# A change to a kernel

A Trainium2 kernel in raw Bass. Each change is traced through the code before it is run; then its result is given, and at the end why.

## The inputs

From the reference program:

~~~python
kernel_name = 'mk_adaln_d1_jaxref_r4_3fa73c'
~~~

The reference program's inputs, by name, type and shape:

~~~text
L0_attn_h_t: float32 [4, 1024, 256]
L0_attn_W_DQ: float32 [256, 32]
L0_attn_b_DQ: float32 [32]
L0_attn_W_UQ: float32 [32, 1024]
L0_attn_b_UQ: float32 [1024]
L0_attn_W_DKV: float32 [256, 32]
L0_attn_b_DKV: float32 [32]
L0_attn_W_UK: float32 [32, 1024]
L0_attn_b_UK: float32 [1024]
L0_attn_W_UV: float32 [32, 1024]
L0_attn_b_UV: float32 [1024]
L0_attn_W_QR: float32 [32, 256]
L0_attn_b_QR: float32 [256]
L0_attn_W_KR: float32 [256, 32]
L0_attn_b_KR: float32 [32]
L0_attn_W_O: float32 [1024, 256]
L0_attn_b_O: float32 [256]
L0_ffn_router_w: float32 [8, 256]
L0_ffn_w1: float32 [8, 256, 1024]
L0_ffn_b1: float32 [8, 1024]
L0_ffn_w2: float32 [8, 1024, 256]
L0_ffn_b2: float32 [8, 256]
L0_c: float32 [4, 256]
L0_wmod: float32 [256, 1536]
~~~

## The kernel

This version passes the check below. Parts that the changes do not touch are left out, as marked.

~~~python
from contextlib import ExitStack
import numpy as np
import concourse.bass as bass
from concourse import mybir
fp32 = mybir.dt.float32
fp16 = mybir.dt.float16
bf16 = mybir.dt.bfloat16
i32 = mybir.dt.int32
u32 = mybir.dt.uint32
ALU = mybir.AluOpType
ACT = mybir.ActivationFunctionType
AX = mybir.AxisListType
P = 128
B, S, D = 4, 1024, 256
H, DK, DC, DR = 8, 128, 32, 32
E, F = 8, 1024
N = B * S
CAP = -(-3 * N // (2 * E))
KD = D // P
ST = S // P
NT = N // P
SLOTS = E * CAP
ET = CAP // P
FT = F // P
HALF = 512
LR = DC + DR
QROWS = 3 * DC + 2
SCALE = float(DK + DR) ** -0.5
# ... lines 29 to 42 stand in the diff
    kept_gates = nc.dram_tensor("kept_gates", [B, 4 * D], fp32).ap()
    ctx = ExitStack()
    with ctx:
        def sem(name):
            return ctx.enter_context(nc.semaphore(name))
        def sb(scope, name, shape, dt=fp32):
            return scope.enter_context(nc.sbuf_tensor(name, shape, dt))
        def ps(scope, name, shape, dt=fp32):
            return scope.enter_context(nc.psum_tensor(name, shape, dt))
        ident = sb(ctx, "ident", [P, P])
        ident16 = sb(ctx, "ident16", [P, P], fp16)
        upto16 = sb(ctx, "upto16", [P, P], fp16)
        ones16 = sb(ctx, "ones16", [P, P], fp16)
        mod = sb(ctx, "mod", [P, B, 4, D])
        GA, SB_, CB, GB = range(4)
        proj = sb(ctx, "proj", [P, KD, D])
        attn_bias = sb(ctx, "attn_bias", [P, D])
        cols = sb(ctx, "cols", [P, 96])
        b1T = cols[:, 0:64].rearrange("p (e f) -> p e f", e=E)
        rwT = cols[:, 64:80].rearrange("p (e k) -> p k e", e=E)
        rev = sb(ctx, "rev", [P, E])
# ... lines 64 to 72 stand in the diff
            eng.wait_ge(const_v, 1)
            for sm, value in waits:
                eng.wait_ge(sm, value)
        inner = ExitStack()
        KA = sb(inner, "KA", [P, N], fp16)
        CQ = sb(inner, "CQ", [QROWS + 1, 2, N], fp16)
        KX = sb(inner, "KX", [QROWS + 1, KRING, S], fp16)
        VV = sb(inner, "VV", [P, NT, VP], fp16)
        V32 = sb(inner, "V32", [P, NT, DC + 1])
# ... lines 82 to 85 left out
        projb = latents.enter_context(nc.sbuf_tensor("projb", [P, B, KD, D], fp32, side="right"))
        one = ExitStack()
        GROUP = 4
        NG = NT // GROUP
        xs = x1
        wk = sb(one, "wk", [P, KD, P])
        wq = sb(one, "wq", [P, KD, 3 * DC])
        bk = sb(one, "bk", [P, 1])
        bq = sb(one, "bq", [3 * DC, 1])
        uq = sb(one, "uq", [QROWS, H * DK])
        qr = sb(one, "qr", [QROWS, H, DR])
        ukv = sb(one, "ukv", [2 * DC, H * DK])
        rows = sb(one, "rows", [96, P])
# ... lines 99 to 105 stand in the diff
        shift_row = sb(one, "shift_row", [B, 2 * D])
        gate_row = sb(one, "gate_row", [B, 4, D])
        shiftT = sb(one, "shiftT", [P, 4, B])
# ... lines 109 to 115 stand in the diff
        rstd = sb(one, "rstd", [P, NT])
        nmr = sb(one, "nmr", [P, NT])
        xn = sb(one, "xn", [P, 4, GROUP, D])
        hT = sb(one, "hT", [P, 2, KD, S])
        sign = sb(one, "sign", [B, 2, D])
        size = sb(one, "size", [B, 2, D])
        gbias = sb(one, "gbias", [P, D])
        t_ps = [ps(one, f"t_ps{n}", [P, HALF]) for n in range(3)]
# ... lines 124 to 132 left out
        const_p = sem("const_p")
# ... lines 134 to 158 left out
        SHIFT, COLUMNS, GATES, UQ, UKV, PROJ, BIAS, FOLD, SIDE = 0, 1, 2, 4, 6, 7, 9, 10, 12
        GATE_STEPS = 5
        with nc.Block() as block:
            @block.sync
            def _(sp):
# ... lines 164 to 186 left out
                    load_x(g)
                sp.wait_ge(gate_steps, GATE_STEPS)
                sp.dma_start(kept_gates, gate_row[:].rearrange("b m d -> b (m d)")).then_inc(gates_kept, 16)
# ... lines 190 to 200 stand in the diff
                    ac.dma_start(dst, src).then_inc(sm, 16)
                load(rows[80:88, :], c.rearrange("b (k p) -> (b k) p", p=P), rows_in)
                load(rows[88:96, :], b_UV.rearrange("(h d) -> h d", d=DK), rows_in)
# ... lines 204 to 255 left out
            def _(pool):
                nc.gpsimd.memset(ident[:], 0.0).then_inc(const_p, 1)
                nc.gpsimd.memset(ident16[:], 0.0).then_inc(const_p, 1)
                nc.gpsimd.memset(upto16[:], 1.0).then_inc(const_p, 1)
                pool.wait_ge(const_p, 3)
                for m in (ident, ident16):
                    nc.gpsimd.affine_select(out=m[:], in_=m[:], compare_op=ALU.not_equal, fill=1.0, base=0,
                                            pattern=[[-1, P]], channel_multiplier=1).then_inc(const_p, 1)
                nc.gpsimd.affine_select(out=upto16[:], in_=upto16[:], compare_op=ALU.is_ge, fill=0.0, base=0,
                                        pattern=[[1, P]], channel_multiplier=-1).then_inc(const_p, 1)
# ... lines 266 to 271 stand in the diff
                def power(g):
# ... lines 273 to 303 stand in the diff
                        nc.vector.bn_stats(stats[:, n, :], xs[:, n, :]).then_inc(ln_v, 1)
                    v.wait_ge(ln_v, g * (2 * GROUP) + GROUP)
                    for n in range(GROUP * g, GROUP * (g + 1)):
                        nc.vector.bn_aggr(mv[:, n, :], stats[:, n, :]).then_inc(ln_v, 1)
                    v.wait_ge(ln_v, (g + 1) * (2 * GROUP))
                    at = slice(g * GROUP, (g + 1) * GROUP)
                    nc.vector.tensor_scalar(vare[:, at], mv[:, at, 1], EPS, None, ALU.add).then_inc(ln_var, 1)
                def shift_of(g):
                    at = slice(g * GROUP, (g + 1) * GROUP)
                    v.wait_ge(ln_rstd, g + 1)
                    nc.vector.scalar_tensor_tensor(nmr[:, at], mv[:, at, 0], -1.0, rstd[:, at], ALU.mult, ALU.mult).then_inc(ln_shift, 1)
                def side_out(n):
                    v.wait_ge(side_ready, n + 1)
                    bank = t_ps[2]
                    if n == SHIFT:
                        nc.vector.tensor_copy(shift_row[:], bank[0:B, :]).then_inc(side_done, 1)
                    elif n == COLUMNS:
                        nc.vector.tensor_copy(shiftT[:, 0:2, :], bank[:, 0:2 * B].rearrange("p (m b) -> p m b", b=B)).then_inc(shift_done, 1)
# ... lines 322 to 354 left out
                def keys_low(b):
                    at = slice(b * S, (b + 1) * S)
# ... lines 357 to 359 left out
                def queries_low(b):
                    at = slice(b * S, (b + 1) * S)
# ... lines 362 to 364 left out
                def take_values(b):
                    v.wait_ge(v_ready, b + 1)
                    tiles = slice(b * ST, (b + 1) * ST)
# ... lines 368 to 406 left out
                nc.vector.tensor_copy(bvrep[:], cols[:, 88:96].unsqueeze(2).broadcast_to([P, H, P])).then_inc(cols_done, 1)
# ... lines 408 to 412 left out
                take_values(0)
                spread(6)
                v.wait_ge(const_p, 9)
# ... lines 416 to 421 stand in the diff
                side_out(PROJ)
                side_out(PROJ + 1)
                shift_of(7)
# ... lines 425 to 440 left out
            def _(te):
                mm = nc.tensor.matmul
                def turn(g):
                    te.wait_ge(ln_xn, GROUP * g + GROUP)
                    for k in range(KD):
# ... lines 446 to 449 left out
                        for t in range(GROUP):
                            last = nc.tensor.transpose(t_ps[k][:, t * P:(t + 1) * P],
                                                       xn[:, g % 4, t, k * P:(k + 1) * P], ident[:])
                        last.then_inc(xT_ready, 1)
                def latent(b, which):
# ... lines 455 to 459 left out
                    for g in range(2):
                        if which == 0:
                            te.wait_ge(hT_ready, 4 * b + 2 * g + 2)
                        for k in range(KD):
                            last = mm(o[0:m, g * HALF:(g + 1) * HALF], w[:, k, :], hT[:, b % 2, k, g * HALF:(g + 1) * HALF],
                                      start=k == 0, stop=k == KD - 1)
                    last.then_inc(kq_ready, 1)
                def values(b):
# ... lines 468 to 470 left out
                    for t in range(ST):
                        last = nc.tensor.transpose(v_ps[:, t, :], KA[:, b * S + t * P:b * S + (t + 1) * P], ident16[:])
                    last.then_inc(v_ready, 1)
                def side(n):
# ... lines 475 to 483 left out
                    if n == COLUMNS:
                        for m in range(4):
                            last = nc.tensor.transpose(bank[:, m * B:(m + 1) * B], shift_row[:, m * P:(m + 1) * P], ident[0:B, 0:B])
                    elif n < UQ:
                        c = 0 if n == SHIFT else n - GATES + 1
                        for k in range(KD):
                            last = mm(bank[0:B, :], silc[:, :, k], wm[:, k, c * HALF:(c + 1) * HALF], start=k == 0, stop=k == KD - 1)
                    elif n < UKV:
                        for h in range(4):
                            last = nc.tensor.transpose(bank[:, h * P:h * P + QROWS], uq[:, (4 * (n - UQ) + h) * DK:(4 * (n - UQ) + h + 1) * DK],
                                                       ident[0:QROWS, 0:QROWS])
                    elif n == UKV:
                        for h in range(H):
                            last = nc.tensor.transpose(bank[:, h * 2 * DC:(h + 1) * 2 * DC], ukv[:, h * DK:(h + 1) * DK],
                                                       ident[0:2 * DC, 0:2 * DC])
                    elif n >= FOLD:
                        for i in range(4):
                            h = 4 * (n - FOLD) + i
                            at = slice(i * P, i * P + QROWS)
                            for r in (0, LR):
                                mm(bank[r:r + DC, at], ukvT[:, h, 0:DC], uqT[:, h, 0:QROWS], start=True, stop=True)
                                last = mm(bank[r + DC:r + LR, at], qr[:, h, :], ident[0:QROWS, 0:QROWS], start=True, stop=True)
# ... lines 506 to 553 left out
        o_n = latents.enter_context(nc.sbuf_tensor("o_n", [P, NT, D], fp32, side="right"))
# ... lines 555 to 599 left out
        with nc.Block() as block:
# ... lines 601 to 718 left out
            def _(v):
# ... lines 720 to 730 left out
                def keys_low(n, f):
                    v.wait_ge(kh_done, 2 * n + f + 1)
                    at = KX[LR:QROWS - 1, n % KRING, f * HALF:(f + 1) * HALF]
# ... lines 734 to 753 left out
        four = ExitStack()
# ... lines 755 to 759 left out
        w2l = sb(four, "w2l", [P, 2, FT, D], fp16)
# ... lines 761 to 764 left out
        w1_high = sem("w1_high")
        w2_high = sem("w2_high")
        w1_low = sem("w1_low")
# ... lines 768 to 777 stand in the diff
        mv3 = sb(three, "mv3", [P, NT, 2])
        var3 = sb(three, "var3", [P, NT])
        rstd3 = sb(three, "rstd3", [P, NT])
        top = sb(three, "top", [P, ST])
        below = sb(three, "below", [P, ST, E])
        ex = sb(three, "ex", [P, ST, E])
        ranked = sb(three, "ranked", [P, ST, E])
        best = sb(three, "best", [P, ST])
        onehot = sb(three, "onehot", [P, ST, E], fp16)
        seen = sb(three, "seen", [P, E])
        earlier = sb(three, "earlier", [P, E], fp16)
        picked = sb(three, "picked", [P, ST, E])
        pos = sb(three, "pos", [P, ST])
        start_of = sb(three, "start_of", [P, ST])
        kept = sb(three, "kept", [P, ST])
# ... lines 793 to 803 stand in the diff
        x1_done = sem("x1_done")
        stat3 = sem("stat3")
        mean3 = sem("mean3")
# ... lines 807 to 809 left out
        divided = sem("divided")
        modulated = sem("modulated")
        turned = sem("turned")
        turned_out = sem("turned_out")
        logits = sem("logits")
# ... lines 815 to 848 stand in the diff
                sp.dma_start(w2f[:], w2_e[1]).then_inc(w2_in, 16)
            @block.scalar
            def _(ac):
                def stage_heads(n):
                    ac.wait_ge(o_turned, n + 1)
                    if n >= 2:
                        ac.wait_ge(projected, n - 1)
                    nc.scalar.activation(stage[:, n % 2, :, :], oT_ps[n % 2][:], ACT.Copy).then_inc(staged, 1)
# ... lines 857 to 863 stand in the diff
                        ac.wait_ge(logits, n - 1)
                    nc.scalar.activation(hsT[:, n % 2, :, :], tr_ps[n % 2][:], ACT.Copy).then_inc(turned_out, 1)
                def exponentials(b):
                    ac.wait_ge(route, b * NROUTE + R_BELOW)
                    if b:
                        ac.wait_ge(route, (b - 1) * NROUTE + R_TOTAL)
                    nc.scalar.activation(ex[:], below[:], ACT.Exp).then_inc(exps3, 1)
                def weight(n):
                    b = n // ST
                    ac.wait_ge(route, b * NROUTE + R_GATE)
                    if b >= 2:
                        ac.wait_ge(gates_out[b % 2], 16)
                    nc.scalar.activation(gb_row[:, b % 2, n % ST, :], mod[:, b, GB, :], ACT.Copy,
                                         scale=gate_of[:, n:n + 1]).then_inc(weighted, 1)
                stage_heads(0)
                for g, j, n in rounds():
                    if n + 1 < NT:
                        stage_heads(n + 1)
                    if 0 <= n - TURN_LAG - 1 < NT:
                        take_turned(n - TURN_LAG - 1)
                    if 0 <= n - SCALE_LAG < NT:
# ... lines 885 to 893 stand in the diff
                ac.wait_ge(w2_in, 16)
                nc.scalar.activation(w2h[:, 0], w2f[:], ACT.Copy).then_inc(w2_high, 1)
            @block.gpsimd
            def _(pool):
                def power(g):
                    at = slice(g * GROUP, (g + 1) * GROUP)
                    pool.wait_ge(var3_done, g + 1)
# ... lines 901 to 929 stand in the diff
                def residual(n):
                    v.wait_ge(projected, n + 1)
                    V.tensor_tensor(x1[:, n, :], a_ps[n % 2][:, 0:D], x1[:, n, :], ALU.add).then_inc(x1_done, 1)
                def spread(n):
                    v.wait_ge(x1_done, n + 1)
                    V.bn_stats(st3[:, n, :], x1[:, n, :]).then_inc(stat3, 1)
                def moments(n):
                    v.wait_ge(stat3, n + 1)
                    V.bn_aggr(mv3[:, n, :], st3[:, n, :]).then_inc(mean3, 1)
                def variances(g):
                    at = slice(g * GROUP, (g + 1) * GROUP)
                    v.wait_ge(mean3, (g + 1) * GROUP)
# ... lines 942 to 948 stand in the diff
                rev_w = rev[:].unsqueeze(1).broadcast_to([P, ST, E])
                first_w = first_slot[:].unsqueeze(1).broadcast_to([P, ST, E])
                def choose(b):
                    lg_ps = lp_ps[b % 2][:, 0, :, :]
                    at = b * NROUTE
                    v.wait_ge(logits, (b + 1) * ST)
                    V.tensor_reduce(top[:], lg_ps, AX.X, ALU.max).then_inc(route, 1)
                    if b:
                        v.wait_ge(exps3, b)
                    v.wait_ge(route, at + 1)
                    V.tensor_tensor(below[:], lg_ps, wide(top[:]), ALU.subtract).then_inc(route, 1)
                    v.wait_ge(route, at + 2)
                    V.scalar_tensor_tensor(ranked[:], below[:], 0.0, rev_w, ALU.is_equal, ALU.mult).then_inc(route, 1)
                    v.wait_ge(route, at + 3)
                    V.tensor_reduce(best[:], ranked[:], AX.X, ALU.max).then_inc(route, 1)
# ... lines 964 to 971 left out
                def place(b):
                    at = b * NROUTE + 7
                    tiles = slice(b * ST, (b + 1) * ST)
                    v.wait_ge(pos_ready, b + 1)
                    V.tensor_tensor(picked[:], lp_ps[b % 2][:, 1, :, :], onehot[:], ALU.mult).then_inc(route, 1)
                    V.tensor_reduce(seen[:], onehot[:].rearrange("p t e -> p e t"), AX.X, ALU.add).then_inc(route, 1)
                    v.wait_ge(route, at + 1)
                    V.tensor_reduce(pos[:], picked[:], AX.X, ALU.add).then_inc(route, 1)
                    v.wait_ge(route, at + 2)
                    if b:
                        V.tensor_tensor(earlier[:], earlier[:], seen[:], ALU.add).then_inc(route, 1)
                    else:
                        V.tensor_copy(earlier[:], seen[:]).then_inc(route, 1)
                    v.wait_ge(route, at + 3)
                    V.tensor_scalar(kept[:], pos[:], float(CAP), None, ALU.is_le).then_inc(route, 1)
                    V.tensor_tensor(slot_f[:], pos[:], start_of[:], ALU.add).then_inc(route, 1)
                    v.wait_ge(exps3, b + 1)
                    V.tensor_reduce(total[:], ex[:], AX.X, ALU.add).then_inc(route, 1)
                    v.wait_ge(route, at + 6)
                    V.scalar_tensor_tensor(moved[:], slot_f[:], trash[:], kept[:], ALU.subtract, ALU.mult).then_inc(route, 1)
# ... lines 992 to 998 stand in the diff
                    if 0 < n <= NT:
                        moments(n - 1)
# ... lines 1001 to 1003 left out
                    if n < NT:
                        spread(n)
                    if j == 1 and routed_at(g) is not None:
# ... lines 1007 to 1012 stand in the diff
                V.tensor_tensor(w2l[:, 0], w2f[:], w2h[:, 0], ALU.subtract).then_inc(w2_low, 1)
            @block.tensor
            def _(te):
                mm = nc.tensor.matmul
                def turn_heads(n):
                    if n >= 2:
                        te.wait_ge(staged, n - 1)
                    for k in range(KD):
                        last = nc.tensor.transpose(oT_ps[n % 2][:, k, :], o_n[:, n, k * P:(k + 1) * P], ident[:])
                    last.then_inc(o_turned, 1)
                def project(n):
# ... lines 1024 to 1026 left out
                    for a in range(KD):
                        last = mm(a_ps[n % 2][:, 0:D], stage[:, n % 2, a, :], projb[:, n // ST, a, :], start=a == 0, stop=a == KD - 1)
                    last.then_inc(projected, 1)
                def turn(n):
                    te.wait_ge(modulated, n + 1)
# ... lines 1032 to 1044 stand in the diff
                def positions(b):
                    te.wait_ge(route, b * NROUTE + R_ONEHOT)
                    pos_ps = lp_ps[b % 2][:, 1, :, :]
                    flat = pos_ps.rearrange("p t e -> p (t e)")
                    mm(flat, upto16[:], onehot[:].rearrange("p t e -> p (t e)"), start=True, stop=False)
                    if b:
                        mm(pos_ps, ones16[:], earlier[:].unsqueeze(1).broadcast_to([P, ST, E]), start=False, stop=False)
                    for t in range(ST - 1):
# ... lines 1053 to 1058 stand in the diff
                    if n + 2 < NT:
                        turn_heads(n + 2)
                    if n < NT:
                        project(n)
                    if 0 <= n - TURN_LAG - 2 < NT:
                        route_logits(n - TURN_LAG - 2)
                    if 0 <= n - TURN_LAG < NT:
# ... lines 1066 to 1076 stand in the diff
        act_h = sb(four, "act_h", [P, FT, CAP], fp16)
        act_l = sb(four, "act_l", [P, FT, CAP], fp16)
        tb = sb(four, "tb", [P, ET, 2 * D])
        yo = sb(four, "yo", [P, ET, D])
        NW = CAP // 2
        TURNS = KD * ET // 4
        xt_ps = [ps(four, f"xt_ps{n}", [P, HALF]) for n in range(2)]
# ... lines 1084 to 1090 stand in the diff
        up_ready = sem("up_ready")
        gelu_done = sem("gelu_done")
        act_high = sem("act_high")
        act_low = sem("act_low")
        y_ready = sem("y_ready")
        y_based = sem("y_based")
        y_gated = sem("y_gated")
        y_whole = sem("y_whole")
# ... lines 1099 to 1138 stand in the diff
                    nc.gpsimd.indirect_dma_start(
                        out=tb[:, s, :], out_offset=None, in_=tbuf,
                        in_offset=bass.IndirectOffsetOnAxis(ap=who(e, s), axis=0),
                        bounds_check=N - 1, oob_is_err=False).then_inc(gathered, 16)
                def send(e, s):
                    pool.wait_ge(y_whole, ET * e + s + 1)
                    nc.gpsimd.indirect_dma_start(
                        out=out_rows, out_offset=bass.IndirectOffsetOnAxis(ap=who(e, s), axis=0),
                        in_=yo[:, s, :], in_offset=None,
                        bounds_check=N - 1, oob_is_err=False).then_inc(returned[s], 16)
                nc.gpsimd.memset(tb[:], 0.0).then_inc(tb_clear, 1)
                pool.wait_ge(tb_clear, 1)
                pool.wait_ge(tokens_out, 16 * 2 * B)
# ... lines 1152 to 1160 stand in the diff
            def _(ac):
                def rows_high(e, r):
                    ac.wait_ge(xt_ready, TURNS * e + r + 1)
                    nc.scalar.activation(xh[:, e % 2, r * HALF:(r + 1) * HALF], xt_ps[(TURNS * e + r) % 2][:],
                                         ACT.Copy).then_inc(xh_done, 1)
# ... lines 1166 to 1173 left out
                def high(e, f):
                    i = FT * e + f
                    if e:
                        ac.wait_ge(y_ready, ET * e)
                    ac.wait_ge(gelu_done, i + 1)
                    nc.scalar.activation(act_h[:, f, :], act_f[:, i % 3, :], ACT.Copy).then_inc(act_high, 1)
                def up_weights_high(e):
                    ac.wait_ge(w1_in, 16 * (e + 1))
                    nc.scalar.activation(w1h[:, e % 2], w1f[:], ACT.Copy).then_inc(w1_high, 1)
                def down_weights_high(e):
                    ac.wait_ge(w2_in, 16 * (e + 1))
                    nc.scalar.activation(w2h[:, e % 2], w2f[:], ACT.Copy).then_inc(w2_high, 1)
                for r in range(TURNS):
                    rows_high(0, r)
                for e in range(E):
                    gelu(e, 0)
                    for f in range(1, FT):
                        gelu(e, f)
                        high(e, f - 1)
                        if e == 0 and f == 4:
                            up_weights_high(1)
                    high(e, FT - 1)
                    if e + 1 < E:
                        for r in range(TURNS):
# ... lines 1198 to 1202 left out
            def _(v):
                V = nc.vector
                def rows_low(e, r):
                    at = slice(r * HALF, (r + 1) * HALF)
                    v.wait_ge(xh_done, TURNS * e + r + 1)
# ... lines 1208 to 1219 left out
                def base(e, s):
# ... lines 1221 to 1226 left out
                    V.tensor_tensor(yo[:, s, :], y_ps[s % 2][:, 0:D], b2w[:, e % 2, :], ALU.add).then_inc(y_based, 1)
                def gate(e, s):
                    i = ET * e + s
                    if s == 0:
                        v.wait_ge(gathered, 16 * ET * (e + 1))
                    v.wait_ge(y_based, i + 1)
                    V.tensor_tensor(yo[:, s, :], yo[:, s, :], tb[:, s, D:2 * D], ALU.mult).then_inc(y_gated, 1)
                def whole(e, s):
                    i = ET * e + s
                    v.wait_ge(y_gated, i + 1)
                    V.tensor_tensor(yo[:, s, :], yo[:, s, :], tb[:, s, 0:D], ALU.add).then_inc(y_whole, 1)
                for r in range(TURNS):
                    rows_low(0, r)
                for e in range(E):
                    for f in range(FT):
                        low(e, f)
                        if f == (1 if e else 4) and e + 1 < E:
                            up_weights_low(e + 1)
                    if e + 1 < E:
                        rows_low(e + 1, 0)
                        rows_low(e + 1, 1)
                    for s in range(ET):
                        base(e, s)
# ... lines 1250 to 1254 left out
                        whole(e, s)
            @block.tensor
            def _(te):
# ... lines 1258 to 1270 stand in the diff
                    if f == 0:
                        te.wait_ge(xl_done, TURNS * (e + 1))
                        te.wait_ge(w1_low, e + 1)
                    if i >= 2:
                        te.wait_ge(gelu_done, i - 1)
                    for w, x, c in ((w1h, xh, 0), (w1h, xl, 1), (w1l, xh, 2)):
                        for k in range(KD):
                            for n in range(2):
                                last = mm(g_ps4[i % 2][:, n, 0:NW], w[:, u, k, f * P:(f + 1) * P],
                                          x[:, u, k * CAP + n * NW:k * CAP + (n + 1) * NW],
                                          start=c == 0 and k == 0, stop=c == 2 and k == KD - 1)
                    last.then_inc(up_ready, 1)
                def down(e, s):
# ... lines 1284 to 1288 left out
                    for f in range(FT):
                        if s == 0:
                            te.wait_ge(act_low, FT * e + f + 1)
                        for x, w, c in ((act_h, w2h, 0), (act_h, w2l, 1), (act_l, w2h, 2)):
                            last = mm(y_ps[s % 2][:, 0:D], x[:, f, s * P:(s + 1) * P], w[:, u, f, :],
# ... lines 1294 to 1325 left out
~~~

## The check

Each version is built for the chip and then run in the instruction-level simulator with its race detector on. The run must end, and the outputs must be finite and agree with the reference within bounds. A version can fail by a data race, a semaphore race, a deadlock, NaN or inf, wrong values, a read of memory that it has not written, or a refusal by the build. The simulator fills memory that was never written with NaN and refuses most reads of bytes that still belong to an earlier tile. The race detector takes semaphore waits and drains, with what follows from them, as order. Queue order serves between TensorE's matmuls and transposes, except in the row-tile case below; on another engine it does not order a compute instruction's write after an earlier compute instruction's read, whatever the distance. It also counts as data races, when nothing orders them, two engines on one PSUM bank and 32-partition quadrant, reads included; two matmuls from different row tiles of one tiling mode into one bank and quadrant; and two Pool instructions in which different Q7 cores both read or both write the same 16 partitions, the cores being counted from each operand's start partition. A wait on an engine's compute instruction covers its earlier compute instructions. Most reads of SBUF or PSUM bytes last written under another tensor's name are refused, padding included.

## Change 1, to the kernel above

~~~diff
--- before.py
+++ after.py
@@ -29,14 +29,14 @@
 EPS = 1e-5
 VC = 2 * DC + 1
 VP = 2 * DC + 2
-ROW = D + 4
-NOBODY = 1 << 20
+BLOCKS = E * ET
 KRING = 4
 def adaln_block(nc, h_t, W_DQ, b_DQ, W_UQ, b_UQ, W_DKV, b_DKV, W_UK, b_UK, W_UV, b_UV, W_QR, b_QR,
                 W_KR, b_KR, W_O, b_O, router_w, w1, b1, w2, b2, c, wmod, out):
     x_tiles = h_t.rearrange("b (t p) d -> p (b t) d", p=P)
     out_tiles = out.rearrange("b (t p) d -> p (b t) d", p=P)
-    xbuf = nc.dram_tensor("xbuf", [SLOTS + P, ROW], fp32).ap()
+    token_rows = nc.dram_tensor("token_rows", [N, D], fp32).ap()
+    token_tiles = token_rows.rearrange("(t p) d -> p t d", p=P)
     tbuf = nc.dram_tensor("tbuf", [N, 2 * D], fp32).ap()
     tbuf_tiles = tbuf.rearrange("(t p) d -> p t d", p=P)
     out_rows = out.rearrange("b s d -> (b s) d")
@@ -64,9 +64,11 @@
         first_slot = sb(ctx, "first_slot", [P, E])
         trash = sb(ctx, "trash", [P, 1])
         minus_half = sb(ctx, "minus_half", [P, ST])
+        lane_of = sb(ctx, "lane_of", [P, P])
+        block_of = sb(ctx, "block_of", [P, BLOCKS])
+        token_parts = sb(ctx, "token_parts", [P, 2, NT], i32)
         x1 = sb(ctx, "x1", [P, NT, D])
         gate_of = sb(ctx, "gate_of", [P, NT])
-        zeroed = sem("zeroed")
         const_v = sem("const_v")
         def wait_apart(eng, *waits):
             waits = [(sm, value if isinstance(value, int) else eng.compute_val(value)) for sm, value in waits]
@@ -99,7 +101,7 @@
         wo = sb(one, "wo", [DK, H, D])
         bo = sb(one, "bo", [1, D])
         wm = sb(one, "wm", [P, KD, 6 * D])
-        iota_i = sb(one, "iota_i", [P, 2 * E + 1], i32)
+        iota_i = sb(one, "iota_i", [P, 2 * E + 1 + P + BLOCKS], i32)
         silc = sb(one, "silc", [P, B, KD])
         bvrep = sb(one, "bvrep", [P, H, P])
         onesrow = sb(one, "onesrow", [1, P])
@@ -109,7 +111,6 @@
         uqT = sb(one, "uqT", [P, H, P])
         ukvT = sb(one, "ukvT", [P, H, 2 * DC])
         G = sb(one, "G", [P, H, QROWS])
-        zeros = sb(one, "zeros", [P, 7, ROW])
         stats = sb(one, "stats", [P, NT, 6])
         mv = sb(one, "mv", [P, NT, 2])
         vare = sb(one, "vare", [P, NT])
@@ -190,11 +191,6 @@
                 sp.wait_ge(gates_kept, 16)
                 sp.dma_start(mod[:].rearrange("p b m d -> p (b m d)"),
                              kept_gates.rearrange("(a b) n -> a (b n)", a=1).broadcast_to([P, B * 4 * D])).then_inc(mod_in, 16)
-                sp.wait_ge(const_v, 3)
-                for n in range((SLOTS + P) // (7 * P)):
-                    sp.dma_start(xbuf[n * 7 * P:(n + 1) * 7 * P, :].rearrange("(p r) d -> p (r d)", p=P),
-                                 zeros[:].rearrange("p r d -> p (r d)")).then_inc(zeroed, 16)
-                sp.wait_ge(zeroed, 16 * ((SLOTS + P) // (7 * P)))
             @block.scalar
             def _(ac):
                 def load(dst, src, sm):
@@ -266,6 +262,11 @@
                 nc.gpsimd.iota(iota_i[:, 0:E], pattern=[[-1, E]], base=E, channel_multiplier=0).then_inc(const_p, 1)
                 nc.gpsimd.iota(iota_i[:, E:2 * E], pattern=[[CAP, E]], base=-1, channel_multiplier=0).then_inc(const_p, 1)
                 nc.gpsimd.iota(iota_i[:, 2 * E:2 * E + 1], pattern=[[0, 1]], base=SLOTS, channel_multiplier=1).then_inc(const_p, 1)
+                nc.gpsimd.iota(iota_i[:, 2 * E + 1:2 * E + 1 + P], pattern=[[1, P]], base=0, channel_multiplier=0).then_inc(const_p, 1)
+                nc.gpsimd.iota(iota_i[:, 2 * E + 1 + P:2 * E + 1 + P + BLOCKS], pattern=[[1, BLOCKS]], base=0,
+                               channel_multiplier=0).then_inc(const_p, 1)
+                nc.gpsimd.iota(token_parts[:, 0, :], pattern=[[P, NT]], base=-N, channel_multiplier=0).then_inc(const_p, 1)
+                nc.gpsimd.iota(token_parts[:, 1, :], pattern=[[0, NT]], base=0, channel_multiplier=1).then_inc(const_p, 1)
                 def fill(n, dst, value):
                     pool.wait_ge(const_p, n)
                     nc.gpsimd.memset(dst, value).then_inc(const_p, 1)
@@ -273,31 +274,28 @@
                     at = slice(g * GROUP, (g + 1) * GROUP)
                     pool.wait_ge(ln_var, g + 1)
                     nc.gpsimd.tensor_tensor(rstd[:, at], vare[:, at], minus_half[:, 0:GROUP], ALU.pow).then_inc(ln_rstd, 1)
-                fill(9, ones16[:], 1.0)
-                fill(10, onesrow[:], 1.0)
-                fill(11, VV[:, :, 2 * DC:VP], 1.0)
-                pool.wait_ge(const_p, 12)
+                fill(13, ones16[:], 1.0)
+                fill(14, onesrow[:], 1.0)
+                fill(15, VV[:, :, 2 * DC:VP], 1.0)
+                pool.wait_ge(const_p, 16)
                 pool.wait_ge(const_v, 1)
                 power(0)
                 pool.wait_ge(ln_rstd, 1)
-                fill(12, KX[3 * DC:QROWS + 1, :, :], -1.0)
-                pool.wait_ge(const_p, 13)
+                fill(16, KX[3 * DC:QROWS + 1, :, :], -1.0)
+                pool.wait_ge(const_p, 17)
                 power(1)
                 pool.wait_ge(ln_rstd, 2)
-                fill(13, CQ[3 * DC:QROWS, 0, :], 1.0)
-                pool.wait_ge(const_p, 14)
+                fill(17, CQ[3 * DC:QROWS, 0, :], 1.0)
+                pool.wait_ge(const_p, 18)
                 power(2)
                 pool.wait_ge(ln_rstd, 3)
-                fill(14, V32[:, :, DC:DC + 1], 1.0)
-                pool.wait_ge(const_p, 15)
+                fill(18, V32[:, :, DC:DC + 1], 1.0)
+                pool.wait_ge(const_p, 19)
                 for g in range(3, NG):
                     power(g)
             @block.vector
             def _(v):
                 nc.vector.memset(minus_half[:], -0.5).then_inc(const_v, 1)
-                nc.vector.memset(zeros[:], 0.0).then_inc(const_v, 1)
-                v.wait_ge(const_v, 2)
-                nc.vector.memset(zeros[:].bitcast(i32)[:, :, D:D + 1], NOBODY).then_inc(const_v, 1)
                 def spread(g):
                     v.wait_ge(x_in[g], 16)
                     for n in range(GROUP * g, GROUP * (g + 1)):
@@ -416,6 +414,8 @@
                 nc.vector.tensor_copy(rev[:], iota_i[:, 0:E])
                 nc.vector.tensor_copy(first_slot[:], iota_i[:, E:2 * E])
                 nc.vector.tensor_copy(trash[:], iota_i[:, 2 * E:2 * E + 1])
+                nc.vector.tensor_copy(lane_of[:], iota_i[:, 2 * E + 1:2 * E + 1 + P])
+                nc.vector.tensor_copy(block_of[:], iota_i[:, 2 * E + 1 + P:2 * E + 1 + P + BLOCKS])
                 shift_of(6)
                 keys_low(1)
                 spread(7)
@@ -768,10 +768,23 @@
         w2_low = sem("w2_low")
         tokens_out = sem("tokens_out")
         gates_out = [sem(f"gates_out{n}") for n in range(2)]
-        scattered = sem("scattered")
+        rows_out = sem("rows_out")
+        collected = sem("collected")
+        xb_clear = sem("xb_clear")
+        xb_in = [sem(f"xb_in{n}") for n in range(ET)]
+        xb = sb(four, "xb", [P, ET, D])
+        slot_token = sb(four, "slot_token", [P, BLOCKS], u32)
+        def who(e, s):
+            return slot_token[:, e * ET + s:e * ET + s + 1]
+        def rows_of(e, s):
+            nc.gpsimd.indirect_dma_start(
+                out=xb[:, s, :], out_offset=None, in_=token_rows,
+                in_offset=bass.IndirectOffsetOnAxis(ap=who(e, s), axis=0),
+                bounds_check=N - 1, oob_is_err=False).then_inc(xb_in[s], 16)
+        HS = 3 * ST
         three = ExitStack()
         stage = sb(three, "stage", [P, 2, KD, P])
-        hs = sb(three, "hs", [P, NT, ROW])
+        hs = sb(three, "hs", [P, HS, D])
         gb_row = sb(three, "gb_row", [P, 2, ST, D])
         hsT = sb(three, "hsT", [P, 2, KD, P])
         st3 = sb(three, "st3", [P, NT, 6])
@@ -793,11 +806,17 @@
         slot_f = sb(three, "slot_f", [P, ST])
         moved = sb(three, "moved", [P, ST])
         total = sb(three, "total", [P, ST])
-        to_slot = sb(three, "to_slot", [P, NT], u32)
+        to_slot = sb(three, "to_slot", [P, ST], i32)
+        block_at = sb(three, "block_at", [P, ST], i32)
+        lane_at = sb(three, "lane_at", [P, ST])
+        block_hot = sb(three, "block_hot", [P, ST, BLOCKS], fp16)
+        token_hot = sb(three, "token_hot", [P, 2, ST, BLOCKS], fp16)
+        lane_hot = sb(three, "lane_hot", [P, ST, P], fp16)
         oT_ps = [ps(three, f"oT_ps{n}", [P, KD, P]) for n in range(2)]
         a_ps = [ps(three, f"a_ps{n}", [P, HALF]) for n in range(2)]
         tr_ps = [ps(three, f"tr_ps{n}", [P, KD, P]) for n in range(2)]
-        lp_ps = [ps(three, f"lp_ps{n}", [P, 2, ST, E]) for n in range(2)]
+        lp_ps = [ps(three, f"lp_ps{n}", [P, 3, ST, E]) for n in range(2)]
+        table_f = sb(three, "table_f", [P, 2, BLOCKS])
         o_turned = sem("o_turned")
         staged = sem("staged")
         projected = sem("projected")
@@ -815,34 +834,40 @@
         exps3 = sem("exps3")
         route = sem("route")
         pos_ready = sem("pos_ready")
-        numbered = sem("numbered")
+        tabled = sem("tabled")
         weighted = sem("weighted")
-        NROUTE = 17
-        R_BELOW, R_ONEHOT, R_TOTAL, R_GATE, R_SLOTS = 2, 5, 14, 16, 17
+        NROUTE = 22
+        R_BELOW, R_ONEHOT, R_TOTAL, R_GATE, R_TOKENS = 2, 5, 14, 16, 22
         GROUP = 4
         NG = NT // GROUP
-        SCALE_LAG, TURN_LAG, SCATTER_LAG = 6, 8, 20
+        SCALE_LAG, TURN_LAG, WEIGHT_LAG = 6, 8, 20
         def rounds():
             for g in range(NG + 3):
                 for j in range(GROUP):
                     yield g, j, GROUP * g + j
         def routed_at(g):
             return g // 2 - 2 if g % 2 == 0 and g >= 4 else None
+        def tabled_at(g):
+            return g // 2 - 2 if g % 2 == 1 and g >= 5 else None
         with nc.Block() as block:
             @block.sync
             def _(sp):
                 sp.dma_start(w1f[:], w1_e[0]).then_inc(w1_in, 16)
                 sp.dma_start(w2f[:], w2_e[0]).then_inc(w2_in, 16)
+                def gates(b):
+                    sp.wait_ge(weighted, (b + 1) * ST)
+                    sp.dma_start(tbuf_tiles[:, b * ST:(b + 1) * ST, D:2 * D], gb_row[:, b % 2, :, :]).then_inc(gates_out[b % 2], 16)
                 for b in range(B):
                     tiles = slice(b * ST, (b + 1) * ST)
                     sp.wait_ge(x1_done, (b + 1) * ST)
                     sp.dma_start(out_tiles[:, tiles, :], x1[:, tiles, :]).then_inc(tokens_out, 16)
                     sp.dma_start(tbuf_tiles[:, tiles, 0:D], x1[:, tiles, :]).then_inc(tokens_out, 16)
-                    if b:
-                        sp.wait_ge(weighted, b * ST)
-                        sp.dma_start(tbuf_tiles[:, (b - 1) * ST:b * ST, D:2 * D], gb_row[:, (b - 1) % 2, :, :]).then_inc(gates_out[(b - 1) % 2], 16)
-                sp.wait_ge(weighted, B * ST)
-                sp.dma_start(tbuf_tiles[:, (B - 1) * ST:B * ST, D:2 * D], gb_row[:, (B - 1) % 2, :, :]).then_inc(gates_out[(B - 1) % 2], 16)
+                    if b >= 2:
+                        gates(b - 2)
+                    sp.wait_ge(modulated, (b + 1) * ST)
+                    sp.dma_start(token_tiles[:, tiles, :], hs[:, b * ST % HS:b * ST % HS + ST, :]).then_inc(rows_out, 16)
+                for b in range(B - 2, B):
+                    gates(b)
                 sp.wait_ge(w1_low, 1)
                 sp.dma_start(w1f[:], w1_e[1]).then_inc(w1_in, 16)
                 sp.wait_ge(w2_low, 1)
@@ -857,7 +882,7 @@
                 def divide(n):
                     ac.wait_ge(rstd3_done, n // GROUP + 1)
                     ac.wait_ge(centred, n + 1)
-                    nc.scalar.activation(hs[:, n, 0:D], hs[:, n, 0:D], ACT.Copy, scale=rstd3[:, n:n + 1]).then_inc(divided, 1)
+                    nc.scalar.activation(hs[:, n % HS, :], hs[:, n % HS, :], ACT.Copy, scale=rstd3[:, n:n + 1]).then_inc(divided, 1)
                 def take_turned(n):
                     ac.wait_ge(turned, n + 1)
                     if n >= 2:
@@ -885,9 +910,9 @@
                         divide(n - SCALE_LAG)
                     if j == 1 and routed_at(g) is not None:
                         exponentials(routed_at(g))
-                    if n - SCATTER_LAG >= 0:
-                        weight(n - SCATTER_LAG)
-                for n in range(NT + 3 * GROUP - SCATTER_LAG, NT):
+                    if n - WEIGHT_LAG >= 0:
+                        weight(n - WEIGHT_LAG)
+                for n in range(NT + 3 * GROUP - WEIGHT_LAG, NT):
                     weight(n)
                 ac.wait_ge(w1_in, 16)
                 nc.scalar.activation(w1h[:, 0], w1f[:], ACT.Copy).then_inc(w1_high, 1)
@@ -901,29 +926,18 @@
                     nc.gpsimd.tensor_tensor(rstd3[:, at], var3[:, at], minus_half[:, 0:GROUP], ALU.pow).then_inc(rstd3_done, 1)
                 def modulate(n):
                     pool.wait_ge(divided, n + 1)
-                    nc.gpsimd.tensor_tensor(hs[:, n, 0:D], hs[:, n, 0:D], mod[:, n // ST, SB_, :], ALU.add).then_inc(modulated, 1)
-                def scatter(n):
-                    if n == 0:
-                        pool.wait_ge(numbered, 2)
-                        pool.wait_ge(zeroed, 16 * ((SLOTS + P) // (7 * P)))
-                    if n % ST == 0:
-                        pool.wait_ge(route, n // ST * NROUTE + R_SLOTS)
-                        pool.wait_ge(modulated, n + ST)
-                    nc.gpsimd.indirect_dma_start(
-                        out=xbuf, out_offset=bass.IndirectOffsetOnAxis(ap=to_slot[:, n:n + 1], axis=0),
-                        in_=hs[:, n, :], in_offset=None).then_inc(scattered, 16)
-                nc.gpsimd.memset(hs[:, :, D:ROW], 0.0).then_inc(numbered, 1)
-                pool.wait_ge(numbered, 1)
-                nc.gpsimd.iota(hs[:].bitcast(i32)[:, :, D], pattern=[[P, NT]], base=0, channel_multiplier=1).then_inc(numbered, 1)
+                    nc.gpsimd.tensor_tensor(hs[:, n % HS, :], hs[:, n % HS, :], mod[:, n // ST, SB_, :], ALU.add).then_inc(modulated, 1)
+                nc.gpsimd.memset(xb[:], 0.0).then_inc(xb_clear, 1)
                 for g, j, n in rounds():
                     if j == 0 and 0 < g <= NG:
                         power(g - 1)
                     if 0 <= n - SCALE_LAG < NT:
                         modulate(n - SCALE_LAG)
-                    if 0 <= n - SCATTER_LAG:
-                        scatter(n - SCATTER_LAG)
-                for n in range(NT + 3 * GROUP - SCATTER_LAG, NT):
-                    scatter(n)
+                pool.wait_ge(xb_clear, 1)
+                pool.wait_ge(rows_out, 16 * B)
+                pool.wait_ge(collected, B)
+                for s in range(ET):
+                    rows_of(0, s)
             @block.vector
             def _(v):
                 V = nc.vector
@@ -942,7 +956,9 @@
                     V.tensor_scalar(var3[:, at], mv3[:, at, 1], EPS, None, ALU.add).then_inc(var3_done, 1)
                 def centre(n):
                     v.wait_ge(mean3, n + 1)
-                    V.scalar_tensor_tensor(hs[:, n, 0:D], x1[:, n, :], mv3[:, n, 0:1], mod[:, n // ST, CB, :],
+                    if n == HS:
+                        v.wait_ge(rows_out, 16)
+                    V.scalar_tensor_tensor(hs[:, n % HS, :], x1[:, n, :], mv3[:, n, 0:1], mod[:, n // ST, CB, :],
                                            ALU.subtract, ALU.mult).then_inc(centred, 1)
                 def wide(ap):
                     return ap.unsqueeze(2).broadcast_to([P, ST, E])
@@ -992,7 +1008,29 @@
                     v.wait_ge(route, at + 7)
                     V.reciprocal(gate_of[:, tiles], total[:]).then_inc(route, 1)
                     v.wait_ge(route, at + 8)
-                    V.tensor_scalar(to_slot[:, tiles], moved[:], trash[:], None, ALU.add).then_inc(route, 1)
+                    V.tensor_scalar(to_slot[:], moved[:], trash[:], None, ALU.add).then_inc(route, 1)
+                    v.wait_ge(route, at + 10)
+                    V.tensor_single_scalar(block_at[:], to_slot[:], 7, ALU.logical_shift_right).then_inc(route, 1)
+                    v.wait_ge(route, at + 11)
+                    V.scalar_tensor_tensor(lane_at[:], block_at[:], -float(P), to_slot[:], ALU.mult, ALU.add).then_inc(route, 1)
+                    if b:
+                        v.wait_ge(tabled, b)
+                    V.tensor_tensor(block_hot[:], block_of[:].unsqueeze(1).broadcast_to([P, ST, BLOCKS]),
+                                    block_at[:].unsqueeze(2).broadcast_to([P, ST, BLOCKS]), ALU.is_equal).then_inc(route, 1)
+                    V.tensor_tensor(lane_hot[:], lane_of[:].unsqueeze(1).broadcast_to([P, ST, P]),
+                                    lane_at[:].unsqueeze(2).broadcast_to([P, ST, P]), ALU.is_equal).then_inc(route, 1)
+                    v.wait_ge(route, at + 13)
+                    V.tensor_tensor(token_hot[:], block_hot[:].unsqueeze(1).broadcast_to([P, 2, ST, BLOCKS]),
+                                    token_parts[:, :, tiles].unsqueeze(3).broadcast_to([P, 2, ST, BLOCKS]), ALU.mult).then_inc(route, 1)
+                def collect(b):
+                    found = lp_ps[b % 2][:, 2, :, :].rearrange("p t e -> p (t e)")[:, 0:BLOCKS]
+                    v.wait_ge(tabled, b + 1)
+                    if b == 0:
+                        V.tensor_scalar(table_f[:, 0, :], found, float(N), None, ALU.add).then_inc(collected, 1)
+                    else:
+                        v.wait_ge(collected, b)
+                        to = table_f[:, b % 2, :] if b < B - 1 else slot_token[:]
+                        V.tensor_tensor(to, found, table_f[:, (b - 1) % 2, :], ALU.add).then_inc(collected, 1)
                 for g, j, n in rounds():
                     if n < NT:
                         residual(n)
@@ -1007,6 +1045,9 @@
                         choose(routed_at(g))
                     if j == 3 and routed_at(g) is not None:
                         place(routed_at(g))
+                    if j == 3 and tabled_at(g) is not None:
+                        collect(tabled_at(g))
+                collect(B - 1)
                 v.wait_ge(w1_high, 1)
                 V.tensor_tensor(w1l[:, 0], w1f[:], w1h[:, 0], ALU.subtract).then_inc(w1_low, 1)
                 v.wait_ge(w2_high, 1)
@@ -1032,13 +1073,14 @@
                     if n >= 2:
                         te.wait_ge(turned_out, n - 1)
                     for k in range(KD):
-                        last = nc.tensor.transpose(tr_ps[n % 2][:, k, :], hs[:, n, k * P:(k + 1) * P], ident[:])
+                        last = nc.tensor.transpose(tr_ps[n % 2][:, k, :], hs[:, n % HS, k * P:(k + 1) * P], ident[:])
                     last.then_inc(turned, 1)
                 def route_logits(n):
                     b, t = n // ST, n % ST
                     te.wait_ge(turned_out, n + 1)
                     if t == 0 and b >= 2:
                         te.wait_ge(route, (b - 1) * NROUTE)
+                        te.wait_ge(collected, b - 1)
                     for k in range(KD):
                         last = mm(lp_ps[b % 2][:, 0, t, :], hsT[:, n % 2, k, :], rwT[:, k, :], start=k == 0, stop=k == KD - 1)
                     last.then_inc(logits, 1)
@@ -1053,6 +1095,14 @@
                         last = mm(pos_ps[:, t + 1:ST, :], ones16[:], onehot[:, t, :].unsqueeze(1).broadcast_to([P, ST - 1 - t, E]),
                                   start=False, stop=t == ST - 2)
                     last.then_inc(pos_ready, 1)
+                def table(b):
+                    te.wait_ge(route, b * NROUTE + R_TOKENS)
+                    found = lp_ps[b % 2][:, 2, :, :].rearrange("p t e -> p (t e)")[:, 0:BLOCKS]
+                    for t in range(ST):
+                        for part in range(2):
+                            last = mm(found, lane_hot[:, t, :], token_hot[:, part, t, :],
+                                      start=t == 0 and part == 0, stop=t == ST - 1 and part == 1)
+                    last.then_inc(tabled, 1)
                 turn_heads(0)
                 turn_heads(1)
                 for g, j, n in rounds():
@@ -1066,11 +1116,12 @@
                         turn(n - TURN_LAG)
                     if j == 2 and routed_at(g) is not None:
                         positions(routed_at(g))
+                    if j == 2 and tabled_at(g) is not None:
+                        table(tabled_at(g))
+                table(B - 1)
         three.close()
         latents.close()
-        XB = 3
         b2w = sb(four, "b2w", [P, 2, D])
-        xb = sb(four, "xb", [P, XB, ET, ROW])
         xh = sb(four, "xh", [P, 2, KD * CAP], fp16)
         xl = sb(four, "xl", [P, 2, KD * CAP], fp16)
         act_f = sb(four, "act_f", [P, 3, CAP])
@@ -1084,7 +1135,6 @@
         g_ps4 = [ps(four, f"g_ps{n}", [P, 2, HALF]) for n in range(2)]
         y_ps = [ps(four, f"y_ps{n}", [P, HALF]) for n in range(2)]
         b2_in = [sem(f"b2_in{n}") for n in range(2)]
-        xb_in = [sem(f"xb_in{n}") for n in range(XB)]
         xt_ready = sem("xt_ready")
         xh_done = sem("xh_done")
         xl_done = sem("xl_done")
@@ -1099,40 +1149,25 @@
         gathered = sem("gathered")
         returned = [sem(f"returned{s}") for s in range(ET)]
         tb_clear = sem("tb_clear")
-        xb_e = xbuf[0:SLOTS, :].rearrange("(e s p) d -> e p s d", p=P, s=ET)
         with nc.Block() as block:
             @block.sync
             def _(sp):
-                def rows_of(e):
-                    if e >= XB:
-                        sp.wait_ge(xt_ready, TURNS * (e - XB + 1))
-                        for s in range(ET):
-                            sp.wait_ge(returned[s], 16 * (e - XB + 1))
-                    sp.dma_start(xb[:, e % XB, :, :], xb_e[e]).then_inc(xb_in[e % XB], 16)
                 def offset_of(e):
                     if e >= 2:
                         sp.wait_ge(y_based, ET * (e - 1))
                     sp.dma_start(b2w[:, e % 2, :], b2[e:e + 1, :].broadcast_to([P, D])).then_inc(b2_in[e % 2], 16)
-                sp.wait_ge(scattered, 16 * NT)
-                rows_of(0)
                 offset_of(0)
-                rows_of(1)
                 offset_of(1)
-                rows_of(2)
                 for e in range(2, E):
                     sp.wait_ge(w1_low, e)
                     sp.dma_start(w1f[:], w1_e[e]).then_inc(w1_in, 16)
                     sp.wait_ge(w2_low, e)
                     sp.dma_start(w2f[:], w2_e[e]).then_inc(w2_in, 16)
                     offset_of(e)
-                    if e + 1 < E:
-                        rows_of(e + 1)
                 for s in range(ET):
                     sp.wait_ge(returned[s], 16 * E)
             @block.gpsimd
             def _(pool):
-                def who(e, s):
-                    return xb[:, e % XB, s, D:D + 1].bitcast(u32)
                 def fetch(e, s):
                     if e:
                         pool.wait_ge(y_whole, ET * (e - 1) + s + 1)
@@ -1152,9 +1187,12 @@
                 for n in range(2):
                     pool.wait_ge(gates_out[n], 16 * B // 2)
                 for e in range(E):
-                    pool.wait_ge(xb_in[e % XB], 16 * (e // XB + 1))
                     for s in range(ET):
                         fetch(e, s)
+                    if e + 1 < E:
+                        pool.wait_ge(xt_ready, TURNS * (e + 1))
+                        for s in range(ET):
+                            rows_of(e + 1, s)
                     for s in range(ET):
                         send(e, s)
             @block.scalar
@@ -1258,13 +1296,14 @@
                 mm = nc.tensor.matmul
                 def turn(e, r):
                     i = TURNS * e + r
-                    te.wait_ge(xb_in[e % XB], 16 * (e // XB + 1))
+                    for s in ((0, 1, 2, 3), (4, 5), ())[r]:
+                        te.wait_ge(xb_in[s], 16 * (e + 1))
                     if i >= 2:
                         te.wait_ge(xl_done, i - 1)
                     for n in range(4 * r, 4 * r + 4):
                         k, s = n // ET, n % ET
                         last = nc.tensor.transpose(xt_ps[i % 2][:, (n % 4) * P:(n % 4 + 1) * P],
-                                                   xb[:, e % XB, s, k * P:(k + 1) * P], ident[:])
+                                                   xb[:, s, k * P:(k + 1) * P], ident[:])
                     last.then_inc(xt_ready, 1)
                 def up(e, f):
                     u, i = e % 2, FT * e + f
~~~

### Trace

1. Diff in order.
   - Constants: `BLOCKS = E*ET` = 48. `xbuf` gives way to `token_rows` [4096, 256].
   - Context: `lane_of`, `block_of`, `token_parts` enter; `zeroed` and `zeros` leave.
   - Sync, first block: the zero fill of `xbuf` and its waits leave.
   - Pool: four iotas raise `const_p`; the fills shift by 4.
   - Vector: the `zeros` memsets leave; two copies enter.
   - Block three: `hs` becomes a ring of `HS` = 24; `xb`, `slot_token`, hot matrices and `table_f` enter; `lp_ps` gains a third plane; `NROUTE` is 22.
   - Sync: `gates(b)` and the `rows_out` DMAs.
   - Pool: scatter leaves; `rows_of(0, s)` enters.
   - Vector: the `rows_out` wait, five route steps, `collect`.
   - TensorE: `table`, and the `collected` wait.
   - Last block: `xb` is single-buffered and filled by indirect gathers.

2. Constants. Three memsets, three selects and three iotas give `const_p` = 9; the new iotas give 13. The fills end at 14, 15, 16, 17, 18, 19, matching `fill(13..18)` and the Pool waits. Vector still waits only for 9, yet copies the outputs of iotas 10 and 11. Is that unordered? `take_values(0)` just before waits `v_ready` 1, which follows the normalised rows and so `ln_rstd` 1. `power(0)` stands behind `pool.wait_ge(const_p, 16)`. That chain covers both iotas. Consumers in left-out lines cannot be checked.

3. Removed waits. `const_v` keeps its first increment, which serves `minus_half`. Both printed `zeroed` waits leave with the DMAs they guarded.

4. Table values. `token_parts` holds 128t-4096 and p. Both are exact in fp16, since the first is a multiple of 128 and the second is below 128. For a filled slot the sum plus N is the token; for an empty slot it is 4096, beyond `bounds_check=N - 1`. Trash slots are 6144+p, whose shift by 7 gives 48, outside `block_of` 0..47. Kept slots are unique, so each cell sums one token. The values hold.

5. PSUM. `lp_ps` takes 3*64*4 = 768 bytes, inside a bank. The matmuls of `table(b)` are one group issued consecutively, and `route_logits` and `positions` stop their groups before it, so its `start` splits no open accumulation. Table 0 runs at g=5, j=2 after route 22, and `collect(0)` follows at j=3. Batch 2 logits start at n=26 behind route 22 and `collected` 1. Table 1 runs at g=7 and batch 3 logits at n=34 behind `collected` 2. Table 3 and `collect(3)` come after the loop. No bank conflict or cycle appears.

6. Route counts. In `place`, `to_slot` makes at+10, `block_at` at+11, `lane_at` at+12, `block_hot` at+13, `lane_hot` at+14, `token_hot` at+15 = 22 for b=0. The waits at+10, at+11 and at+13 cover `to_slot`, `block_at` and `block_hot`. `lane_hot` reads `lane_at` with no wait for at+12. Is that a race? `block_hot` stands between writer and reader. The Trainium skill's VectorE page says one intervening DVE op removes the stale read on silicon. The stated queue rule denies a write after an earlier read at any distance, which this is not. It remains a possible data race if the detector demands a semaphore here as well.

7. Overwriting of the tables. For b≥1 `v.wait_ge(tabled, b)` precedes `block_hot`, `lane_hot` and `token_hot`, so TensorE has finished reading `lane_hot` and `token_hot`. The next `lane_at` write waits for the new at+10, beyond the old `lane_hot`.

8. The `hs` ring. `centre(24)` reuses slot 0. TensorE readers 0..7: `choose(0)` at n=17 waited `logits` 8, which closes them. The DMA reader has only `if n == HS: v.wait_ge(rows_out, 16)`. Sync issues batch 0 after `modulated` 8 and batch 1 after `modulated` 16, both with `.then_inc(rows_out, 16)`. Does anything hold batch 1 until that wait passes or batch 0 lands? `modulated` 16 is Pool's `modulate(15)` at n=21 and does not need `centre(24)`. Sync has no `rows_out` wait between the DMAs. Batch 1 may thus be in flight while batch 0 still is, before Vector reaches `centre(24)`.

9. Count by hand: batch 0 may have posted 12 and batch 1 another 4, giving 16 with four engines of batch 0 outstanding. The Trainium skill's page "DMA: Bandwidth & Descriptors" states this hazard for two DMAs sharing one semaphore, and says one issuing queue gives no completion order. The `gates_out` pair differs: its second DMA on one semaphore follows `weighted` steps that waited for the first. Nothing similar serves `rows_out`. The threshold 16 can be met by different increments, and `centre(24)` could overwrite rows still being read.

10. Other `rows_out` use. Pool waits 64, the full total. `collected` reaches 4, `xb_clear` covers the memset, and the gathers use separate `xb_in[s]`. These close.

11. Last block. `rows_of(e+1, s)` waits `xt_ready` 3(e+1), so all transposes of e are done. Turn r=0 needs s 0..3; r=1 needs 4, 5, 0, 1; r=2 needs 2..5. The tuple covers all. Each `xb_in[s]` has one DMA at a time. Skipped rows keep zero or older finite values, and their sends are skipped.

12. Space. `hs` shrinks from 33280 to 24576 bytes, while `xb` adds 6144 and the hot matrices 4352; the total cannot be formed.

13. Weighing. Values, banks and the gather chain hold. The step 6 read is comparatively weak, with an intervening instruction. The partial threshold on `rows_out` follows from the printed queues and should be met as a semaphore race, unless the detector orders DMAs of one queue.

Verdict before the run: it fails with a semaphore race (chance of passing: 32 in 100).

### Result

The version failed with a data race.

~~~text
RaceCondition: Single-core race (core 0)
READ(lane_at) without proper synchronization with prior op WRITE(lane_at) which is DVE instruction #915, but this READ is only synchronized with DVE instructions through #914.
Prior Instruction I-11664 : DVE TensorScalarPtr wait:S[route]>=18 out=[dt.float32@lane_at_set:[[8, 128], [1, 8]]] in=[dt.int32@block_at_set:[[8, 128], [1, 8]], -128, dt.int32@to_slot_set:[[8, 128], [1, 8]]] op0=AluOpType.mult reverse0=False op1=AluOpType.add reverse1=False apply_transpose=False is_tensor_scalar_addr=False is_scalar_tensor_tensor=True is_tensor_tensor_scan=False negate_second_output=False  update:S[route]++1
Current Instruction I-11666 : DVE TensorTensor out=[dt.float16@lane_hot_set:[[1024, 128], [1, 1024]]] in=[dt.float32@lane_of_set:[[128, 128], [0, 8], [1, 128]], dt.float32@lane_at_set:[[8, 128], [1, 8], [0, 128]]] op=AluOpType.is_equal  update:S[route]++1
~~~

## Trying a fix

Step 6 found it: the `lane_hot` read (I-11666) follows the `lane_at` write (#915, I-11664) but reaches only #914. That write waits `route` 18, so a repair needs 19, `at + 12`. Step 9's separate `rows_out` fault needs its DMAs made successive.

~~~diff
--- before.py
+++ after.py
@@ -866,4 +866,6 @@
                         gates(b - 2)
                     sp.wait_ge(modulated, (b + 1) * ST)
+                    if b:
+                        sp.wait_ge(rows_out, 16 * b)
                     sp.dma_start(token_tiles[:, tiles, :], hs[:, b * ST % HS:b * ST % HS + ST, :]).then_inc(rows_out, 16)
                 for b in range(B - 2, B):
@@ -1018,4 +1020,5 @@
                     V.tensor_tensor(block_hot[:], block_of[:].unsqueeze(1).broadcast_to([P, ST, BLOCKS]),
                                     block_at[:].unsqueeze(2).broadcast_to([P, ST, BLOCKS]), ALU.is_equal).then_inc(route, 1)
+                    v.wait_ge(route, at + 12)
                     V.tensor_tensor(lane_hot[:], lane_of[:].unsqueeze(1).broadcast_to([P, ST, P]),
                                     lane_at[:].unsqueeze(2).broadcast_to([P, ST, P]), ALU.is_equal).then_inc(route, 1)
~~~

The `at + 12` wait names the `lane_at` increment, and no `route` count moves. The sync wait puts each later `rows_out` increment after all earlier ones, so 16 in `centre` can mean only batch 0. Both waits look back to work already issued, so neither should close a cycle. No space is added. The remaining risk is a fault in the table, the gathers or the last block that the stop at #915 kept hidden. Chance of passing: 77 in 100.

The patched version failed with a data race.

~~~text
RaceCondition: Single-core race (core 0)
WRITE(act_l) without proper synchronization with prior op READ(gb_row) that updates gates_out1 to 32, but this WRITE only waited on gates_out1 >= 16. The prior op is SDMA packets on HWDGE queue of SP (qSPDynamicHW) engines 0,1,2,3,4,5,6,7,8,9,10,11,12,13,14,15 (#77 on engine 0).
Prior Instruction I-10976 :  SP DMACopy wait:S[weighted]>=32 out=[dt.float32@tbuf_set+1573120:[[512, 128], [65536, 8], [1, 256]]] in=[dt.float32@gb_row_set+2048:[[4096, 128], [256, 8], [1, 256]]] queue=qSPDynamicHW mode=Copy oob_is_err=True cce_op=AluOpType.bypass single_packet=False ant_dge_precooked=True  update:S[gates_out1]+=16
[cut]
~~~

### A second try, on top of the first

The `lane_at` message is gone; another fault, hidden behind it, now shows. Vector writes `act_l` over bytes of `gb_row`, while the `gates(3)` DMA (I-10976, `weighted` 32) that brings `gates_out1` to 32 may still read them; the writer is known only past 16. The rest is cut. Before change 1, `rows_of(0)` ran on SP's queue after the gates DMAs, so on each ring its writes followed their reads, and `xb_in` carried this to the last block. The change moved `rows_of` to Pool, whose gathers wait for `rows_out` and `collected` only. By the printed sizes `act_h` likely overlaps `gb_row` too, also the half of `gates(2)`. A repair must put both semaphores at 32 before `xb_in` can rise; one place ahead of `rows_of(0, s)` serves all later writers.

~~~diff
--- before.py
+++ after.py
@@ -939,4 +939,6 @@
                 pool.wait_ge(rows_out, 16 * B)
                 pool.wait_ge(collected, B)
+                for n in range(2):
+                    pool.wait_ge(gates_out[n], 16 * B // 2)
                 for s in range(ET):
                     rows_of(0, s)
~~~

Each `gates_out` semaphore receives two DMAs, so 32 is its full total and no partial count can pass. `act_h` and `act_l` are written only after TensorE has used rows that `xb_in` announces, hence after these waits. The last gates need ACT's `weighted` 32, which needs nothing from Pool after `modulate(31)`, so no cycle should form. What stays open is another overlay or an order lost with the old SP loads, further into the expert loop. Chance of passing: 77 in 100.

The patched version passed the check.

The run confirms that both reported races are gone; the patched version was not run on a chip. It cures them. The sync wait was not tested alone. It gives up overlapping `rows_out` DMAs, and the first gathers lose overlap with the last gates DMAs. "wait for `rows_out` and `collected` only" is false: `pool.wait_ge(xb_clear, 1)` also stands there. The second forecast's order of writers rests partly on left-out lines. Pool's later `gates_out` waits are now redundant. The tries' "needs its DMAs made successive" and "must put both semaphores at 32 before `xb_in` can rise" are too strict: a semaphore of its own for batch 0's DMA, and waits on `gates_out` at the writers of the reused bytes, would order the same accesses.

## Why change 1 failed

The first case is decided by the check's rule: semaphore waits and drains give order, while among compute instructions queue order serves only between TensorE's matmuls and transposes, except in the row-tile case. `v.wait_ge(route, at + 12)` is therefore a real ordering edge. Before the change neither `lane_at` nor its reader existed.

The second case is decided by the ring rule: within one ring a later packet's write comes after an earlier packet's read, and nothing is ordered across rings. Reused SBUF bytes then need a chain from the DMA's completion, or from a later packet of the same rings, to the new writer. The old SP load of `xb` gave that chain without any wait that named it.

On a chip, the Trainium skill's VectorE page says that one intervening DVE op removes the stale read it measured, and `block_hot` intervenes with 384 elements per partition. Page and message therefore differ, and for the `lane_at` pair harm is unlikely. That page measured other operand shapes, and this kernel on a chip is not run.

The trace in hindsight. Step 6 left a certain fault as "a possible data race". The neighbouring lines show the same demand: `v.wait_ge(route, at + 10)` before the reader of `to_slot`, and `v.wait_ge(route, at + 13)` before the reader of `block_hot`. Counting `lane_at` as at+12 against the standing wait at+11 settled the result on every schedule.

Step 13 then ranked a threshold that different increments may meet above that unordered read. The `rows_out` suspicion of steps 8 and 9 is sound: batch 1's increments are ordered neither after the wait in `centre` nor after those of batch 0. No message reports it: the first run stopped at `lane_at`, and the later versions carry the first try's sync wait. Whether this check would raise it was not tested.

Step 10 closed the gathers by their own waits, and step 12 looked at space only as a total. Neither asked what the moved load had ordered. Step 1 had listed that `xb` is now filled by indirect gathers. From there the question was which SP reads of block three the old load had followed, and whose bytes the last block reuses. `gb_row` was the answer.

To carry over. When a chain of dependent VectorE instructions is added, list each operand's producing semaphore value and look for a wait at or above it before the read, or a drain or another chain of waits that covers the write. An unrelated instruction between writer and reader does not serve this race detector, even where a skill page measured it as enough on trn2. When a DMA is moved to another queue, list what its old place in the ring ordered, and where no other chain orders such a reader before its bytes are reused, add a wait that does.
